# A change to a kernel

A Trainium2 kernel in raw Bass. Each change is traced through the code before it is run; then its result is given, and at the end why.

## The inputs

From the reference program:

~~~python
kernel_name = 'mk_sandwich_d1_jaxref_r4_b2c2d7'
_drawn_inputs = setup_inputs
def setup_inputs(seed: int=0):
    np.random.seed(seed)
    _w = jnp.asarray
    def _L0_attn_setup():
        import jax, jax.numpy as jnp
        import numpy as np
        import math
        B, T, D = (4, 1024, 512)
        H = 16
        HD = D // H
        L = 64
        K_TOP = 4
        key = jax.random.key(seed)
        ks = jax.random.split(key, 10)
        lim = 1.0 / math.sqrt(D)
        u = lambda k, shape: jax.random.uniform(k, shape, jnp.float32, -lim, lim)
        return {'hidden_states': jax.random.normal(ks[0], (B, T, D), jnp.float32), 'Wq': u(ks[1], (D, D)), 'bq': u(ks[2], (D,)), 'Wk': u(ks[3], (D, D)), 'bk': u(ks[4], (D,)), 'Wv': u(ks[5], (D, D)), 'bv': u(ks[6], (D,)), 'Wo': u(ks[7], (D, D)), 'bo': u(ks[8], (D,)), 'latent_keys': jax.random.normal(ks[9], (L, D), jnp.float32) * 0.1}
    _L0_attn_in = _L0_attn_setup()
    def _L0_ffn_setup():
        import jax, jax.numpy as jnp
        import numpy as np
        D_MODEL = 512
        D_EXPERT = 2048
        EPS = 1e-08
        def ternary_quant(w):
            scale = jnp.mean(jnp.abs(w)) + EPS
            q = jnp.clip(jnp.round(w / scale), -1.0, 1.0) * scale
            return w + jax.lax.stop_gradient(q - w)
        key = jax.random.key(seed)
        k_x, k_up, k_gate, k_down = jax.random.split(key, 4)
        std_in = 1.0 / np.sqrt(D_MODEL)
        std_exp = 1.0 / np.sqrt(D_EXPERT)
        return {'x': jax.random.normal(k_x, (4, 512, D_MODEL), dtype=jnp.float32), 'W_up': jax.random.normal(k_up, (D_EXPERT, D_MODEL), dtype=jnp.float32) * std_in, 'W_gate': jax.random.normal(k_gate, (D_EXPERT, D_MODEL), dtype=jnp.float32) * std_in, 'W_down': jax.random.normal(k_down, (D_MODEL, D_EXPERT), dtype=jnp.float32) * std_exp}
    _L0_ffn_in = _L0_ffn_setup()
    _d = {'L0_attn_hidden_states': _L0_attn_in['hidden_states'], 'L0_attn_Wq': _L0_attn_in['Wq'], 'L0_attn_bq': _L0_attn_in['bq'], 'L0_attn_Wk': _L0_attn_in['Wk'], 'L0_attn_bk': _L0_attn_in['bk'], 'L0_attn_Wv': _L0_attn_in['Wv'], 'L0_attn_bv': _L0_attn_in['bv'], 'L0_attn_Wo': _L0_attn_in['Wo'], 'L0_attn_bo': _L0_attn_in['bo'], 'L0_attn_latent_keys': _L0_attn_in['latent_keys'], 'L0_ffn_W_up': _L0_ffn_in['W_up'], 'L0_ffn_W_gate': _L0_ffn_in['W_gate'], 'L0_ffn_W_down': _L0_ffn_in['W_down']}
    _x0 = _d['L0_attn_hidden_states']
    _d['L0_attn_hidden_states'] = jax.random.normal(jax.random.fold_in(jax.random.key(seed), 1), (2, 2048, 512), dtype=_x0.dtype)
    del _x0
    return _d
def setup_inputs(seed=0):
    import zlib
    import numpy as np
    out = dict(_drawn_inputs(seed))
    spreads = {}
    factors = {'L0_attn_bq': 3.303}
    for name, (base, spread) in spreads.items():
        noise = np.random.default_rng([zlib.crc32(name.encode()), seed]).standard_normal(out[name].shape)
        drawn = base * np.exp(spread * noise) if base else spread * noise
        out[name] = jnp.asarray(drawn.astype(out[name].dtype))
    for name, factor in factors.items():
        out[name] = (out[name] * factor).astype(out[name].dtype)
    return out
~~~

## The kernel

This version passes the check below. Parts that the changes do not touch are left out, as marked.

~~~python
from contextlib import ExitStack
import concourse.bass as bass
from concourse import mybir
ALU = mybir.AluOpType
ACT = mybir.ActivationFunctionType
AX = mybir.AxisListType
F32 = mybir.dt.float32
F16 = mybir.dt.float16
U32 = mybir.dt.uint32
RMAX = bass.bass_isa.ReduceOp.max
RADD = bass.bass_isa.ReduceOp.add
P = 128
D = 512
KD = D // P
H = 16
HD = D // H
NL = 64
TOPK = 4
E = 2048
NE = E // P
TT = 4
CH = TT * P
# ... lines 23 to 31 left out
PROJ = AS / (XS * WS)
PS = 2.0 ** 11
# ... lines 34 to 85 stand in the diff
    NCH = x.shape[0] * x.shape[1] // CH
    with ExitStack() as ctx:
        def sb(name, shape, dt=F32):
            return ctx.enter_context(nc.sbuf_tensor(name, shape, dt))
        def sem(name):
            return ctx.enter_context(nc.semaphore(name))
# ... lines 92 to 97 left out
        wT = [[sb(f"w{w}_{s}", [P, KD, D], F16) for s in ("hi", "lo")] for w in ("q", "v", "o")]
        latL = [sb(f"latL_{s}", [P, KD, 4 * NL], F16) for s in ("hi", "lo")]
        latV = [sb(f"latV_{s}", [P, H // 2, 2 * HD], F16) for s in ("hi", "lo")]
        bo_b = sb("bo_b", [P, D])
        id32 = sb("id32", [P, P])
# ... lines 103 to 109 stand in the diff
        PT = sb("PT", [P, 2, 8, CH], F16)
        X1T = sb("X1T", [P, 2, KD, CH], F16)
        hT = sb("hT", [P, 2, NE, CH], F16)
        ugt = sb("ugt", [P, 4, CH])
# ... lines 114 to 120 stand in the diff
        mvy = sb("mvy", [P, 2, 2])
# ... lines 122 to 129 left out
        rs1 = sb("rs1", [P, TT])
        rsy = sb("rsy", [P, 2])
        rsx = sb("rsx", [P, 2])
        rsf = sb("rsf", [P, 2])
        rcf = sb("rcf", [P, 2])
        nb1 = sb("nb1", [P, TT])
        nbx = sb("nbx", [P, 2])
# ... lines 137 to 164 left out
        ring = ctx.enter_context(nc.psum_tensor("ring", [P, 4, CH], F32))
        PER = {}
        def csem(name, n):
            PER[name] = n
            return sem(name)
        x_in_loaded = csem("x_in_loaded", 16)
        x_res_loaded = [sem(f"x_res_loaded{t}") for t in range(TT)]
# ... lines 172 to 192 stand in the diff
        f_stats, f_mean, f_var, f_rstd, f_scale, f_bias, f_sum = (sem(f"f_{n}") for n in ("stats", "mean", "var", "rstd", "scale", "bias", "sum"))
# ... lines 194 to 199 stand in the diff
        mx_ready, mg_ready, ma_ready, sc_step, scales = (sem(n) for n in ("mx_ready", "mg_ready", "ma_ready", "sc_step", "scales"))
        wt_done, wt_hi, wt_lo = sem("wt_done"), sem("wt_hi"), sem("wt_lo")
        lat_done, lat_hi, lat_lo = sem("lat_done"), sem("lat_hi"), sem("lat_lo")
        asum_done, tot_ready, tota_ready, tern_step = (sem(n) for n in ("asum_done", "tot_ready", "tota_ready", "tern_step"))
# ... lines 204 to 210 stand in the diff
            if not isinstance(v, int) or v > 0:
                eng.wait_ge(s, v)
# ... lines 213 to 223 left out
        stages = [stage_hT, stage_mix, stage_hT]
# ... lines 225 to 227 left out
        ASUM_DVE = (4, 5, 6, 7)
# ... lines 229 to 231 left out
        xv = x.rearrange("b (c p t) d -> (b c) p t d", p=P, t=TT)
        ov = out.rearrange("b (c p t) d -> (b c) p t d", p=P, t=TT)
        def residual(is_last):
            return x_in if is_last else x1
# ... lines 236 to 240 left out
        def chunk(v, c):
            return v[c] if isinstance(c, int) else v[bass.ds(c, 1)].rearrange("a p t d -> (a p) t d")
# ... lines 243 to 249 left out
        WSCALE = (0, 2, 3)
# ... lines 251 to 290 stand in the diff
        @block.tensor
        def _(pe):
            def body(i, kind, att, ffn, nxt):
                plan = plans[kind]
                j = i - 1
                def bank_of(what, c, n):
                    bank, before = plan[(what, c, n)]
                    if before:
                        pk, pc, pn = before
# ... lines 300 to 317 stand in the diff
                        bank = bank_of("WT", 0, KD * w + m)
# ... lines 319 to 339 left out
                def project(w, bank, m, stop):
                    n = 0
# ... lines 342 to 354 stand in the diff
                def logits(t):
                    for b in range(2):
                        bank = bank_of("L", 0, 2 * t + b)
# ... lines 358 to 361 left out
                        for g in (2 * b, 2 * b + 1):
                            for n, (a, c) in enumerate(((0, 0), (0, 1), (1, 0))):
                                last = pe.matmul(ring[:, bank, (g % 2) * 256:(g % 2) * 256 + 256],
# ... lines 365 to 385 stand in the diff
                        for s in range(2):
                            last = pe.matmul(ring[64 * s:64 * s + 64, bank, :], latV[a][:, 2 * m + s, :],
                                             PT[:, c, 2 * m + s, :], start=False, stop=(n == 2), skip_group_check=True)
                    last.then_inc(vw_done, 1)
                def wo(t):
                    bank = bank_of("WO", 0, t)
                    if t == 0:
                        wait(pe, a_lo, i, KD, KD)
                    n = 0
                    for k in range(KD):
                        for a, b in ((0, 0), (0, 1), (1, 0)):
                            n += 1
                            last = pe.matmul(ring[:, bank, :], qaT[a][:, k, t * P:(t + 1) * P], wT[2][b][:, k, :],
                                             start=(n == 1), stop=(n == 3 * KD))
# ... lines 400 to 406 stand in the diff
                            for b in range(2):
                                last = pe.matmul(ug[:, 2 * (e % 2) + s, :], w[:, k, e * P:(e + 1) * P], X1T[:, b, k, :],
                                                 start=(k == 0 and b == 0), stop=(k == KD - 1 and b == 1))
                    last.then_inc(ug_done, 1)
                def down(t):
                    bank = bank_of("DN", -1, t)
                    for e in range(NE):
                        if t == 0:
                            wait(pe, h_lo, j, NE, e + 1)
                        for a in range(2):
                            last = pe.matmul(ring[:, bank, :], hT[:, a, e, t * P:(t + 1) * P], td[:, e, :],
                                             start=(e == 0 and a == 0), stop=(e == NE - 1 and a == 1))
# ... lines 419 to 497 stand in the diff
            def body(i, kind, att, ffn, nxt):
                plan = plans[kind]
                j = i - 1
                def blocks(what, c, n):
# ... lines 502 to 531 stand in the diff
                    for m in range(KD):
                        act.wait_ge(wt_done, KD * w + m + 1)
                        act.activation(wT[w][0][:, :, m * P:(m + 1) * P], blocks("WT", 0, KD * w + m), ACT.Copy,
                                       scale=up[:, WSCALE[w]:WSCALE[w] + 1]).then_inc(wt_hi, 1)
# ... lines 536 to 587 left out
                def exp4(t):
                    wait(act, d4_ready, i, TT, t + 1)
                    act.activation(d4[:, t % 2, :, :], d4[:, t % 2, :, :], ACT.Exp).then_inc(e4_ready, 1)
# ... lines 591 to 602 stand in the diff
                        wait(act, q_lo, i, KD, m + 3)
# ... lines 604 to 614 left out
                def hidden_hi(e):
# ... lines 616 to 618 left out
                    act.activation(hT[:, 0, e, :], ugt[:, 2 + e % 2, :], ACT.Copy).then_inc(h_hi, 1)
                def out_rows(t):
                    wait(act, f_sum, j, TT, t + 1)
# ... lines 622 to 633 stand in the diff
                if att:
                    for m in range(KD):
                        q(m)
                        if kind == "first" and m == 1:
                            abs_sum(2, 3)
# ... lines 639 to 667 stand in the diff
                        tanh(e)
# ... lines 669 to 672 left out
                    if e in (2, 4, 8, 12):
                        exp4((2, 4, 8, 12).index(e))
# ... lines 675 to 723 stand in the diff
        def _(pool):
            pool.memset(id32[:, :], 0.0).then_inc(id_zeroed, 1)
# ... lines 726 to 754 left out
            def body(i, kind, att, ffn, nxt):
# ... lines 756 to 762 left out
                def shift(t):
                    wait(pool, replaced, i, TT, t + 1)
                    buf = Lb[:, t % 2, :, 0:NL]
                    pool.tensor_tensor(buf, buf, v8[:, t % 2, :, 0:1].broadcast_to([P, H, NL]), ALU.subtract).then_inc(shifted, 1)
# ... lines 767 to 773 stand in the diff
                def hidden_lo(e):
                    wait(pool, h_hi, j, NE, e + 1)
                    pool.tensor_tensor(hT[:, 1, e, :], ugt[:, 2 + e % 2, :], hT[:, 0, e, :], ALU.subtract).then_inc(h_lo, 1)
# ... lines 777 to 836 left out
        def _(dve):
# ... lines 838 to 888 left out
            def body(i, kind, att, ffn, nxt):
                plan = plans[kind]
                j = i - 1
                def blocks(what, c, n):
                    return ring[:, plan[(what, c, n)][0], :].rearrange("p (k b) -> p k b", k=KD)
# ... lines 894 to 905 left out
                def ln1_biases(c):
                    wait(dve, ln1_rstd, i + c, 1, 1)
                    dve.scalar_tensor_tensor(out=nb1[:, :], in0=mv1[:, :, 0], scalar=-1.0, in1=rs1[:, :],
# ... lines 909 to 916 stand in the diff
                        dve.scalar_tensor_tensor(out=wT[w][1][:, :, m * P:(m + 1) * P], in0=blocks("WT", 0, KD * w + m),
# ... lines 918 to 929 left out
                def latV_lo():
                    dve.wait_ge(lat_hi, 2)
                    for hh in range(2):
                        rows = slice(NL * hh, NL * hh + NL)
                        last = dve.scalar_tensor_tensor(out=latV[1][rows, :, hh * HD:(hh + 1) * HD],
                                                        in0=latr[rows, :].rearrange("p (j h d) -> p j h d", h=2, d=HD)[:, :, hh, :],
                                                        scalar=up[rows, 2:3], in1=latV[0][rows, :, hh * HD:(hh + 1) * HD],
                                                        op0=ALU.mult, op1=ALU.subtract)
# ... lines 938 to 945 stand in the diff
                                             in1=ug[:, 2 * (e % 2), :], op0=ALU.add, op1=ALU.mult).then_inc(t1_ready, 1)
                    wait(dve, t1_ready, j, NE, e + 1)
                    wait(dve, h_lo, j, NE, e - 1)
# ... lines 949 to 979 left out
                def select(t):
                    wait(dve, e_ready, i, TT, t + 1)
# ... lines 982 to 994 stand in the diff
                    dve.bn_stats(stf[:, s, :], ring[:, plan[("DN", -1, t)][0], :]).then_inc(f_stats, 1)
                    wait(dve, f_stats, j, TT, t + 1)
                    dve.sem_inc(own_wait, 1)
                    dve.bn_aggr(mvf[:, s, :], stf[:, s, :]).then_inc(f_mean, 1)
                    wait(dve, f_mean, j, TT, t + 1)
                    dve.tensor_scalar(vaf[:, s:s + 1], mvf[:, s, 1:2], cf[:, 1:2], cf[:, 1:2], ALU.mult, ALU.mult).then_inc(f_varc, 1)
                    wait(dve, f_varc, j, TT, t + 1)
                    dve.tensor_scalar(vaf[:, s:s + 1], vaf[:, s:s + 1], EPS, None, ALU.add).then_inc(f_var, 1)
# ... lines 1003 to 1012 left out
                    dve.scalar_tensor_tensor(out=buf, in0=ring[:, plan[("DN", -1, t)][0], :], scalar=rcf[:, s:s + 1], in1=buf, op0=ALU.mult, op1=ALU.add).then_inc(f_sum, 1)
# ... lines 1014 to 1020 left out
                    dve.scalar_tensor_tensor(out=row[:, s, :], in0=ring[:, plan[("WO", 0, t)][0], :], scalar=clo[:, 1:2],
                                             in1=bo_b[:, :], op0=ALU.mult, op1=ALU.add).then_inc(y_ready, 1)
# ... lines 1023 to 1038 left out
                    dve.tensor_scalar((nby_last if kind == "last" else nby)[:, t:t + 1], mvy[:, s, 0:1], rsy[:, s:s + 1], -1.0, ALU.mult, ALU.mult)
# ... lines 1040 to 1079 left out
                if kind == "first":
                    tern_total(0)
                    tern_scale_of(0)
                    after = {0: [(maxes, 0, 0), (maxes, 0, 1), (slots, 0), (replace, 0, 0), (replace, 0, 1)],
# ... lines 1084 to 1103 stand in the diff
                    y_c(3)
# ... lines 1105 to 1115 stand in the diff
                        hidden(e)
# ... lines 1117 to 1139 stand in the diff
                    y_b(0)
# ... lines 1141 to 1149 stand in the diff
                if att:
# ... lines 1151 to 1182 left out
~~~

## The check

Each version is built for the chip and then run in the instruction-level simulator with its race detector on. The run must end, and the outputs must be finite and agree with the reference within bounds. A version can fail by a data race, a semaphore race, a deadlock, NaN or inf, wrong values, a read of memory that it has not written, or a refusal by the build. The simulator fills memory that was never written with NaN and refuses most reads of bytes that still belong to an earlier tile.

## Change 1, to the kernel above

~~~diff
--- before.py
+++ after.py
@@ -34,52 +34,40 @@
 HS = 2.0 ** -26
 TINY = 2.0 ** -100
 def pe_order(kind):
-    att, ffn, nxt = kind != "tail", kind != "first", kind in ("first", "mid")
+    att, ffn = kind != "tail", kind != "first"
     o = []
     if kind == "first":
-        o += [("S1", 0, t) for t in range(TT)] + [("WT", 0, n) for n in range(KD)]
+        o += [("WT", 0, n) for n in range(KD)]
     if att:
         o += [("Q", 0, m) for m in range(KD)]
-    if ffn and att:
-        o += [("T2", -1, 2), ("T2", -1, 3)]
-    if att:
         o += [("L", 0, n) for n in range(4)]
         if kind == "first":
             o += [("WT", 0, n) for n in range(KD, 3 * KD)]
-        for t in range(TT - 1):
-            o += [("PT", 0, 2 * t), ("PT", 0, 2 * t + 1)]
-            if t < 2:
-                o += [("L", 0, 2 * t + 4), ("L", 0, 2 * t + 5)]
+        o += [("L", 0, n) for n in range(4, 8)]
     if ffn:
-        o += [("DN", -1, 0)]
-    if att:
-        o += [("PT", 0, 6), ("PT", 0, 7)]
-    if ffn:
-        o += [("DN", -1, 1)]
+        o += [("DN", -1, 0), ("DN", -1, 1)]
     if att:
         o += [("VW", 0, m) for m in range(KD)]
-    if nxt:
-        o += [("S1", 1, 0), ("S1", 1, 1)]
     if ffn:
         o += [("DN", -1, 2)]
-    if kind == "last":
-        o += [("WO", 0, t) for t in range(TT)] + [("T2", 0, 0), ("T2", 0, 1), ("DN", -1, 3), ("T2", 0, 2), ("T2", 0, 3)]
-        return o
     if att:
         o += [("WO", 0, 0), ("WO", 0, 1)]
-    if nxt:
-        o += [("S1", 1, 2), ("S1", 1, 3)]
+    if kind == "last":
+        return o + [("WO", 0, 2), ("WO", 0, 3), ("DN", -1, 3)]
     if ffn:
         o += [("DN", -1, 3)]
     if att:
-        o += [("WO", 0, 2), ("WO", 0, 3), ("T2", 0, 0), ("T2", 0, 1)]
+        o += [("WO", 0, 2), ("WO", 0, 3)]
     return o
 def ring_plan(kind):
     if kind == "first":
         seq = pe_order(kind)
         shift = -len(seq) % 4
         return {job: ((n + shift) % 4, seq[n - 4] if n >= 4 else None) for n, job in enumerate(seq)}
-    before = [(w, c - 1, n) for w, c, n in pe_order("first" if kind == "mid" else "mid" if kind == "last" else "last")[-4:]]
+    if kind == "tail":
+        before = [(w, c - 1, n) for w, c, n in pe_order("last")[-4:]]
+    else:
+        before = [("WO", -1, 1), ("WO", -1, 2), ("WO", -1, 2), ("WO", -1, 3)]
     seq = before + pe_order(kind)
     return {seq[n]: (n % 4, seq[n - 4]) for n in range(4, len(seq))}
 def build(nc, x, Wq, bq, Wv, bv, Wo, bo, lat, Wu, Wg, Wd, out):
@@ -103,7 +91,7 @@
         id16 = sb("id16", [P, P], F16)
         x_in = sb("x_in", [P, TT, D])
         x1 = sb("x1", [P, TT, D])
-        xT = [sb(f"xT_{s}", [P, KD, CH], F16) for s in ("hi", "lo")]
+        XT = sb("XT", [P, 2, KD, CH], F16)
         qaT = [sb(f"qaT_{s}", [P, KD, CH], F16) for s in ("hi", "lo")]
         Lb = sb("Lb", [P, 2, H, LW])
         Lr = sb("Lr", [P, H, LW])
@@ -114,7 +102,8 @@
         p32 = sb("p32", [P, 2, CH])
         Pb = p32[:, :, :].rearrange("p a b -> p (a b)")
         row = sb("row", [P, 2, D])
-        xn = sb("xn", [P, 2, D])
+        xn = sb("xn", [P, D])
+        halves = sb("halves", [P, 2, 2 * D], F16)
         mv1 = sb("mv1", [P, TT, 2])
         st1 = sb("st1", [P, TT, 6])
         sty = sb("sty", [P, 2, 6])
@@ -172,21 +161,21 @@
         out_stored = [sem(f"out_stored{t}") for t in range(TT)]
         ln1_stats, ln1_mean, ln1_var, ln1_rstd, ln1_bias = (sem(f"ln1_{n}") for n in ("stats", "mean", "var", "rstd", "bias"))
         xn1_ready = sem("xn1_ready")
-        s1_done, x_hi, x_lo = sem("s1_done"), sem("x_hi"), sem("x_lo")
+        x_hi, x_lo, x_t = sem("x_hi"), sem("x_lo"), [sem(f"x_t{s}") for s in range(2)]
         q_done, q32_ready, q_hi, q_lo = sem("q_done"), sem("q32_ready"), sem("q_hi"), sem("q_lo")
         l_done, l_ready = sem("l_done"), sem("l_ready")
         top8, v8_ready, d4_ready, e4_ready = sem("top8"), sem("v8_ready"), sem("d4_ready"), sem("e4_ready")
         sum_ready, recip_ready = sem("sum_ready"), sem("recip_ready")
         replaced, shifted, e_ready = sem("replaced"), sem("shifted"), sem("e_ready")
         p_raw, p_ready = sem("p_raw"), sem("p_ready")
-        pt_done, pt_hi, pt_lo = sem("pt_done"), sem("pt_hi"), sem("pt_lo")
+        p_hi, p_lo, p_t = sem("p_hi"), sem("p_lo"), sem("p_t")
         vw_done, a32_ready, a_hi, a_lo = sem("vw_done"), sem("a32_ready"), sem("a_hi"), sem("a_lo")
         wo_done, y_ready = sem("wo_done"), sem("y_ready")
         y_stats, y_mean, y_var, y_rstd = (sem(f"y_{n}") for n in ("stats", "mean", "var", "rstd"))
         x1_ready = sem("x1_ready")
         ln2_stats, ln2_mean, ln2_var, ln2_rstd, ln2_bias = (sem(f"ln2_{n}") for n in ("stats", "mean", "var", "rstd", "bias"))
         xn2_ready = sem("xn2_ready")
-        t2_done, x1_hi, x1_lo = sem("t2_done"), sem("x1_hi"), sem("x1_lo")
+        x1_hi, x1_lo, x1_t = sem("x1_hi"), sem("x1_lo"), [sem(f"x1_t{s}") for s in range(2)]
         ug_done, tanh_ready, t1_ready, h32_ready = sem("ug_done"), sem("tanh_ready"), sem("t1_ready"), sem("h32_ready")
         h_hi, h_lo = sem("h_hi"), sem("h_lo")
         dn_done = sem("dn_done")
@@ -194,6 +183,7 @@
         f_varc = sem("f_varc")
         out_ready = sem("out_ready")
         own_wait = sem("own_wait")
+        own_wait_sp = sem("own_wait_sp")
         aw_loaded = [sem(f"aw_loaded{n}") for n in range(7)]
         w_loaded = [sem(f"w_loaded{n}") for n in range(24)]
         zeroed, id_zeroed, consts, idents = sem("zeroed"), sem("id_zeroed"), sem("consts"), sem("idents")
@@ -204,7 +194,7 @@
         tern_scale = sem("tern_scale")
         own_below, own_asum = sem("own_below"), sem("own_asum")
         below_ready, tern_ready, tp_done, tp_evicted = (sem(n) for n in ("below_ready", "tern_ready", "tp_done", "tp_evicted"))
-        FREED = {"S1": (x_lo, TT), "Q": (q32_ready, KD), "T2": (x1_lo, TT), "L": (l_ready, 8), "PT": (pt_lo, 8),
+        FREED = {"Q": (q32_ready, KD), "L": (l_ready, 8),
                  "DN": (f_sum, TT), "WT": (wt_lo, 3 * KD), "VW": (a32_ready, KD), "WO": (y_ready, TT)}
         def wait(eng, s, c, per, n):
             v = c * per + max(n, 0)
@@ -251,40 +241,98 @@
         block = ctx.enter_context(nc.Block())
         @block.sync
         def _(sp):
-            def load_ffn(w, W):
+            def load_ffn(w, W, *pieces):
                 v = W.rearrange("(q r p) d -> q p r d", p=P, r=2)
-                for q in range(8):
+                for q in pieces:
                     sp.dma_start(stages[w][q].rearrange("p (r d) -> p r d", r=2), v[q]).then_inc(w_loaded[8 * w + q], 16)
+            def transpose_rows(dst, t, done):
+                sp.dma_start_transpose(dst[:, :, :, t * P:(t + 1) * P].rearrange("p s k t -> p (s k) t"),
+                                       halves[:, t % 2, :]).then_inc(done[t % 2], 16)
             sp.dma_start(x_in[:, :, :], xv[0]).then_inc(x_in_loaded, 16)
             sp.dma_start(raw_a[0].rearrange("p (m d) -> p m d", m=KD), Wq.rearrange("(m p) d -> p m d", p=P)).then_inc(aw_loaded[0], 16)
             for s in range(2):
                 sp.dma_start(latr[NL * s:NL * s + NL, :], lat).then_inc(aw_loaded[3], 16)
             sp.dma_start(bqc[:, :], bq.rearrange("(m p) -> p m", p=P), allow_slow_non_contiguous=True).then_inc(aw_loaded[4], 16)
-            load_ffn(0, Wu)
+            load_ffn(0, Wu, 0, 1, 2, 3)
+            for t in range(TT):
+                sp.wait_ge(x_lo, t + 1)
+                transpose_rows(XT, t, x_t)
+            load_ffn(0, Wu, 4, 5, 6, 7)
             sp.dma_start(bvc[:, :], bv.rearrange("(m p) -> p m", p=P), allow_slow_non_contiguous=True).then_inc(aw_loaded[5], 16)
             sp.dma_start(raw_a[1].rearrange("p (m d) -> p m d", m=KD), Wv.rearrange("(m p) d -> p m d", p=P)).then_inc(aw_loaded[1], 16)
             sp.dma_start(raw_a[2].rearrange("p (m d) -> p m d", m=KD), Wo.rearrange("(m p) d -> p m d", p=P)).then_inc(aw_loaded[2], 16)
-            load_ffn(1, Wg)
+            load_ffn(1, Wg, *range(8))
             sp.dma_start(bo_b[:, :], bo.rearrange("(a d) -> a d", a=1).broadcast_to([P, D])).then_inc(aw_loaded[6], 16)
             def body(i, kind, att, ffn, nxt):
+                def s1(t):
+                    wait(sp, x_lo, i + 1, TT, t + 1)
+                    sp.sem_inc(own_wait_sp, 1)
+                    wait(sp, vw_done, i, KD, KD)
+                    sp.sem_inc(own_wait_sp, 1)
+                    transpose_rows(XT, t, x_t)
+                def t2(c, t):
+                    wait(sp, x1_lo, i + c, TT, t + 1)
+                    sp.sem_inc(own_wait_sp, 1)
+                    wait(sp, ug_done, i + c, NE, 0)
+                    sp.sem_inc(own_wait_sp, 1)
+                    transpose_rows(X1T, t, x1_t)
+                def pt(t):
+                    wait(sp, p_lo, i, TT, t + 1)
+                    sp.sem_inc(own_wait_sp, 1)
+                    wait(sp, vw_done, i, KD, 0)
+                    sp.sem_inc(own_wait_sp, 1)
+                    sp.dma_start_transpose(PT[:, :, :, t * P:(t + 1) * P].rearrange("p s k t -> p (s k) t"),
+                                           halves[:, :, :].rearrange("p s d -> p (s d)")).then_inc(p_t, 16)
+                def out(t):
+                    wait(sp, out_ready, i - 1, TT, t + 1)
+                    sp.dma_start(chunk(ov, i - 1)[:, t, :], residual(kind == "tail")[:, t, :]).then_inc(out_stored[t], 16)
+                    if nxt:
+                        wait(sp, out_stored[t], i, 16, 0)
+                        sp.dma_start(x1[:, t, :], chunk(xv, i)[:, t, :]).then_inc(x_res_loaded[t], 16)
+                def down_piece(q):
+                    sp.wait_ge(tern_ready, q + 1)
+                    sp.dma_start(stages[2][q], Wd.rearrange("(a p) (b e) -> a b p e", p=P, b=2)[q // 2, q % 2]).then_inc(w_loaded[16 + q], 16)
+                if ffn and att:
+                    t2(-1, 2)
+                    t2(-1, 3)
                 if nxt:
                     wait(sp, xn1_ready, i, TT, TT)
                     sp.dma_start(x_in[:, :, :], chunk(xv, i + 1)).then_inc(x_in_loaded, 16)
                 if kind == "first":
-                    v = Wd.rearrange("(a p) (b e) -> a b p e", p=P, b=2)
-                    for q in range(8):
-                        sp.wait_ge(tern_ready, q + 1)
-                        sp.dma_start(stages[2][q], v[q // 2, q % 2]).then_inc(w_loaded[16 + q], 16)
+                    for q in range(6):
+                        down_piece(q)
+                    pt(0)
+                    down_piece(6)
+                    down_piece(7)
+                    pt(1)
+                    pt(2)
+                    pt(3)
                     sp.wait_ge(tp_done, 16)
                     for t in range(TT):
                         sp.dma_start(x1[:, t, :], xv[0, :, t, :]).then_inc(x_res_loaded[t], 16)
+                elif att:
+                    for t in range(TT):
+                        pt(t)
                 if ffn:
-                    for t in range(TT):
-                        wait(sp, out_ready, i - 1, TT, t + 1)
-                        sp.dma_start(chunk(ov, i - 1)[:, t, :], residual(kind == "tail")[:, t, :]).then_inc(out_stored[t], 16)
-                        if nxt:
-                            wait(sp, out_stored[t], i, 16, 0)
-                            sp.dma_start(x1[:, t, :], chunk(xv, i)[:, t, :]).then_inc(x_res_loaded[t], 16)
+                    out(0)
+                    out(1)
+                if nxt:
+                    s1(0)
+                    s1(1)
+                if ffn:
+                    out(2)
+                if nxt:
+                    s1(2)
+                    s1(3)
+                if ffn and kind != "last":
+                    out(3)
+                if att:
+                    t2(0, 0)
+                    t2(0, 1)
+                if kind == "last":
+                    t2(0, 2)
+                    t2(0, 3)
+                    out(3)
             bodies(sp, body)
             for t in range(TT):
                 sp.wait_ge(out_stored[t], 16 * NCH)
@@ -300,18 +348,6 @@
                         s, per = FREED[pk]
                         wait(pe, s, i + pc, per, pn + 1)
                     return bank
-                def transposed_rows(bank, t):
-                    for k in range(KD):
-                        last = pe.transpose(ring[:, bank, k * P:(k + 1) * P], xn[:, t % 2, k * P:(k + 1) * P], id32[:, :])
-                    return last
-                def s1(c, t):
-                    bank = bank_of("S1", c, t)
-                    wait(pe, xn1_ready, i + c, TT, t + 1)
-                    transposed_rows(bank, t).then_inc(s1_done, 1)
-                def t2(c, t):
-                    bank = bank_of("T2", c, t)
-                    wait(pe, xn2_ready, i + c, TT, t + 1)
-                    transposed_rows(bank, t).then_inc(t2_done, 1)
                 def weights(w):
                     pe.wait_ge(aw_loaded[w], 16)
                     for m in range(KD):
@@ -342,13 +378,14 @@
                     for k in range(KD):
                         for a, b in ((0, 0), (0, 1), (1, 0)):
                             n += 1
-                            last = pe.matmul(ring[:, bank, :], wT[w][a][:, k, m * P:(m + 1) * P], xT[b][:, k, :],
+                            last = pe.matmul(ring[:, bank, :], wT[w][a][:, k, m * P:(m + 1) * P], XT[:, b, k, :],
                                              start=(n == 1), stop=(stop and n == 3 * KD), skip_group_check=not stop)
                     return last
                 def q(m):
                     bank = bank_of("Q", 0, m)
                     if m == 0:
-                        wait(pe, x_lo, i, TT, TT)
+                        for s in range(2):
+                            wait(pe, x_t[s], i, 32, 32)
                         if kind == "first":
                             pe.wait_ge(wt_lo, KD)
                     project(0, bank, m, True).then_inc(q_done, 1)
@@ -365,21 +402,13 @@
                                                  qaT[a][:, g, t * P:(t + 1) * P], latL[c][:, g, :],
                                                  start=(n == 0), stop=(n == 2))
                         last.then_inc(l_done, 1)
-                def pt(t):
-                    wait(pe, p_ready, i, TT, t + 1)
-                    for b in range(2):
-                        bank = bank_of("PT", 0, 2 * t + b)
-                        for k in range(4):
-                            h = 8 * b + 2 * k
-                            last = pe.transpose(ring[:, bank, k * P:(k + 1) * P], Pb[:, h * NL:(h + 2) * NL], id32[:, :])
-                        last.then_inc(pt_done, 1)
                 def vw(m):
                     bank = bank_of("VW", 0, m)
                     if m == 0 and kind == "first":
                         pe.wait_ge(wt_lo, 3 * KD)
                     project(1, bank, m, False)
                     if m == 0:
-                        wait(pe, pt_lo, i, 8, 8)
+                        wait(pe, p_t, i, 16 * TT, 16 * TT)
                         if kind == "first":
                             pe.wait_ge(lat_lo, 2)
                     for n, (a, c) in enumerate(((0, 0), (0, 1), (1, 0))):
@@ -400,7 +429,8 @@
                     last.then_inc(wo_done, 1)
                 def upgate(e):
                     if e == 0:
-                        wait(pe, x1_lo, j, TT, TT)
+                        for s in range(2):
+                            wait(pe, x1_t[s], j, 32, 32)
                     wait(pe, h32_ready, j, NE, e - 1)
                     for s, w in ((0, tu), (1, tg)):
                         for k in range(KD):
@@ -419,79 +449,45 @@
                     last.then_inc(dn_done, 1)
                 if kind == "first":
                     pe.wait_ge(idents, 1)
-                    for t in range(TT):
-                        s1(0, t)
                     weights(0)
                     latents()
                 if att:
                     for m in range(KD):
                         q(m)
-                if ffn and att:
-                    t2(-1, 2)
-                    t2(-1, 3)
-                if att:
                     logits(0)
                     logits(1)
                 if kind == "first":
                     weights(1)
-                    after = {1: [(weights, 2)], 5: [(pt, 0), (logits, 2)], 8: [(pt, 1), (logits, 3)], 11: [(pt, 2)], 14: [(pt, 3)], 15: [(vw, 0)],
+                    after = {1: [(weights, 2)], 5: [(logits, 2)], 8: [(logits, 3)], 15: [(vw, 0)],
                              17: [(vw, 1)], 19: [(vw, 2)], 21: [(vw, 3)],
-                             23: [(s1, 1, 0), (s1, 1, 1), (wo, 0), (wo, 1), (s1, 1, 2), (s1, 1, 3), (wo, 2), (wo, 3),
-                                  (t2, 0, 0), (t2, 0, 1)]}
+                             23: [(wo, 0), (wo, 1), (wo, 2), (wo, 3)]}
                     for n in range(24):
                         ternary(n)
                         for f, *a in after.get(n, ()):
                             f(*a)
                     return
                 for e in range(NE):
-                    if ffn:
-                        upgate(e)
-                    if not att:
-                        continue
-                    if e == 5:
-                        pt(0)
+                    upgate(e)
+                    if att and e == 5:
                         logits(2)
-                    if e == 9:
-                        pt(1)
+                    if att and e == 9:
                         logits(3)
-                    if e == 13:
-                        pt(2)
-                if ffn:
-                    down(0)
-                if att:
-                    pt(3)
-                if ffn:
-                    down(1)
+                down(0)
+                down(1)
                 if att:
                     for m in range(KD):
                         vw(m)
-                if nxt:
-                    s1(1, 0)
-                    s1(1, 1)
-                if ffn:
-                    down(2)
-                if kind == "last":
-                    for t in range(TT):
-                        wo(t)
-                    t2(0, 0)
-                    t2(0, 1)
-                    down(3)
-                    t2(0, 2)
-                    t2(0, 3)
-                    return
+                down(2)
                 if att:
                     wo(0)
                     wo(1)
-                if nxt:
-                    s1(1, 2)
-                    s1(1, 3)
-                if ffn:
-                    down(3)
-                if att:
+                if kind == "last":
                     wo(2)
                     wo(3)
-                    t2(0, 0)
-                    t2(0, 1)
+                down(3)
+                if nxt:
+                    wo(2)
+                    wo(3)
             bodies(pe, body)
         @block.scalar
         def _(act):
@@ -502,30 +498,38 @@
                     return ring[:, plan[(what, c, n)][0], :].rearrange("p (k b) -> p k b", k=KD)
                 def s1_rows(c, t):
                     wait(act, ln1_bias, i + c, 1, 1)
+                    if t:
+                        wait(act, x_lo, i + c, TT, t)
+                    elif kind == "first":
+                        wait(act, x_lo, c, TT, 0)
+                    else:
+                        wait(act, x1_lo, i - 1, TT, TT)
+                    act.activation(xn[:, :], x_in[:, t, :], ACT.Identity, scale=rs1[:, t:t + 1],
+                                   bias=nb1[:, t:t + 1]).then_inc(xn1_ready, 1)
+                    wait(act, xn1_ready, i + c, TT, t + 1)
                     if t < 2:
-                        wait(act, t2_done, i + c - 2, TT, t + 3)
+                        wait(act, p_t, i + c, 16 * TT, 0)
                     else:
-                        wait(act, s1_done, i + c, TT, t - 1)
-                    act.activation(xn[:, t % 2, :], x_in[:, t, :], ACT.Identity, scale=rs1[:, t:t + 1],
-                                   bias=nb1[:, t:t + 1]).then_inc(xn1_ready, 1)
-                def s1_hi(c, t):
-                    wait(act, s1_done, i + c, TT, t + 1)
-                    wait(act, vw_done, i + c, KD, 0)
-                    act.activation(xT[0][:, :, t * P:(t + 1) * P], blocks("S1", c, t), ACT.Copy).then_inc(x_hi, 1)
+                        wait(act, x_t[t % 2], i + c, 32, 16)
+                    act.activation(halves[:, t % 2, 0:D], xn[:, :], ACT.Copy).then_inc(x_hi, 1)
                 def t2_rows(c, t):
                     wait(act, ln2_bias, i + c, TT, t + 1)
+                    if t:
+                        wait(act, x1_lo, i + c, TT, t)
+                    elif nxt:
+                        wait(act, x_lo, i + 1, TT, TT)
+                    else:
+                        wait(act, x1_lo, i - 1, TT, TT)
+                    act.activation(xn[:, :], residual(kind == "last" and c == 0)[:, t, :], ACT.Identity, scale=rsx[:, t % 2:t % 2 + 1],
+                                   bias=nbx[:, t % 2:t % 2 + 1]).then_inc(xn2_ready, 1)
+                    wait(act, xn2_ready, i + c, TT, t + 1)
                     if t >= 2:
-                        wait(act, t2_done, i + c, TT, t - 1)
+                        wait(act, x1_t[t % 2], i + c, 32, 16)
                     elif nxt:
-                        wait(act, s1_done, i + 1, TT, t + 3)
+                        wait(act, x_t[t % 2], i + 1, 32, 32)
                     else:
-                        wait(act, t2_done, i - 1, TT, t + 3)
-                    act.activation(xn[:, t % 2, :], residual(kind == "last" and c == 0)[:, t, :], ACT.Identity, scale=rsx[:, t % 2:t % 2 + 1],
-                                   bias=nbx[:, t % 2:t % 2 + 1]).then_inc(xn2_ready, 1)
-                def t2_hi(c, t):
-                    wait(act, t2_done, i + c, TT, t + 1)
-                    wait(act, ug_done, i + c, NE, 0)
-                    act.activation(X1T[:, 0, :, t * P:(t + 1) * P], blocks("T2", c, t), ACT.Copy).then_inc(x1_hi, 1)
+                        wait(act, p_t, i, 16 * TT, 16 * TT)
+                    act.activation(halves[:, t % 2, 0:D], xn[:, :], ACT.Copy).then_inc(x1_hi, 1)
                 def weights_hi(w):
                     if w < 2:
                         act.wait_ge(scales, w + 1)
@@ -591,12 +595,16 @@
                 def exps(t):
                     wait(act, shifted, i, TT, t + 1)
                     act.activation(Lb[:, t % 2, :, 0:NL], Lb[:, t % 2, :, 0:NL], ACT.Exp).then_inc(e_ready, 1)
-                def pt(t):
-                    for b in range(2):
-                        wait(act, pt_done, i, 8, 2 * t + b + 1)
-                        wait(act, vw_done, i, KD, 0)
-                        act.activation(PT[:, 0, 4 * b:4 * b + 4, t * P:(t + 1) * P], blocks("PT", 0, 2 * t + b),
-                                       ACT.Copy, scale=PS).then_inc(pt_hi, 1)
+                def probs_hi(t):
+                    wait(act, p_ready, i, TT, t + 1)
+                    if t:
+                        wait(act, p_t, i, 16 * TT, 16 * t)
+                    for s in range(2):
+                        if t == 0 and ffn:
+                            wait(act, x1_t[s], i - 1, 32, 32)
+                        elif t == 0:
+                            wait(act, x_t[s], i, 32, 32)
+                    act.activation(halves[:, 0, :], Pb, ACT.Copy, scale=PS).then_inc(p_hi, 1)
                 def vw(m):
                     wait(act, vw_done, i, KD, m + 1)
                     if m < 2:
@@ -622,12 +630,8 @@
                     buf = residual(kind == "tail")[:, t, :]
                     act.activation(buf, buf, ACT.Identity, bias=nbf[:, t % 2:t % 2 + 1]).then_inc(out_ready, 1)
                 if kind == "first":
-                    s1_rows(0, 0)
-                    s1_rows(0, 1)
                     for t in range(TT):
-                        s1_hi(0, t)
-                        if t < 2:
-                            s1_rows(0, t + 2)
+                        s1_rows(0, t)
                     weights_hi(0)
                     latL_hi()
                     abs_sum(0, 1)
@@ -639,29 +643,23 @@
                         if ffn and m == 1:
                             t2_rows(-1, 2)
                             t2_rows(-1, 3)
-                if ffn and att:
-                    t2_hi(-1, 2)
-                    t2_hi(-1, 3)
                 if att:
                     logits(0)
                     logits(1)
                 if kind == "first":
                     weights_hi(1)
                     after = {0: [(exp4, 0), (abs_sum, 8)], 1: [(exps, 0), (abs_sum, 9)], 2: [(abs_sum, 10, 11), (weights_hi, 2), (latV_hi,)],
-                             3: [(abs_sum, 12, 13)], 4: [(abs_sum, 14, 15)], 5: [(exp4, 1)], 6: [(pt, 0), (logits, 2), (exps, 1)],
-                             8: [(exp4, 2), (abs_sum, 16, 17)], 9: [(pt, 1), (logits, 3), (exps, 2), (abs_sum, 18, 19)],
-                             10: [(abs_sum, 20, 21)], 11: [(exp4, 3), (abs_sum, 22, 23)], 12: [(pt, 2), (exps, 3)],
-                             15: [(pt, 3)], 16: [(vw, 0)], 18: [(vw, 1), (s1_rows, 1, 0)], 20: [(vw, 2), (s1_rows, 1, 1)],
+                             3: [(abs_sum, 12, 13)], 4: [(abs_sum, 14, 15)], 5: [(probs_hi, 0), (exp4, 1)], 6: [(logits, 2), (exps, 1)],
+                             8: [(exp4, 2), (abs_sum, 16, 17)], 9: [(probs_hi, 1), (logits, 3), (exps, 2), (abs_sum, 18, 19)],
+                             10: [(abs_sum, 20, 21)], 11: [(exp4, 3), (abs_sum, 22, 23)], 12: [(probs_hi, 2), (exps, 3)],
+                             15: [(probs_hi, 3)], 16: [(vw, 0)], 18: [(vw, 1), (s1_rows, 1, 0)], 20: [(vw, 2), (s1_rows, 1, 1)],
                              22: [(vw, 3)],
-                             24: [(s1_hi, 1, 0), (s1_rows, 1, 2), (s1_hi, 1, 1), (s1_rows, 1, 3), (s1_hi, 1, 2), (s1_hi, 1, 3),
-                                  (t2_rows, 0, 0), (t2_rows, 0, 1)]}
+                             24: [(s1_rows, 1, 2), (s1_rows, 1, 3), (t2_rows, 0, 0), (t2_rows, 0, 1)]}
                     for n in range(25):
                         if n:
                             evict_ternary(n - 1)
                         for f, *a in after.get(n, ()):
                             f(*a)
-                    t2_hi(0, 0)
-                    t2_hi(0, 1)
                     return
                 for e in range(NE):
                     if ffn:
@@ -675,49 +673,40 @@
                     if e in (3, 6, 10, 14):
                         exps((3, 6, 10, 14).index(e))
                     if e == 5:
-                        pt(0)
+                        probs_hi(0)
                         logits(2)
                     if e == 9:
-                        pt(1)
+                        probs_hi(1)
                         logits(3)
                     if e == 13:
-                        pt(2)
+                        probs_hi(2)
                 if ffn:
                     hidden_hi(NE - 1)
+                if att:
+                    probs_hi(3)
+                if ffn:
+                    out_rows(0)
                 if nxt:
                     s1_rows(1, 0)
                     s1_rows(1, 1)
                 if ffn:
-                    out_rows(0)
-                if att:
-                    pt(3)
-                if ffn:
                     out_rows(1)
                 if att:
                     for m in range(KD):
                         vw(m)
-                if nxt:
-                    s1_hi(1, 0)
-                    s1_rows(1, 2)
-                    s1_hi(1, 1)
-                    s1_rows(1, 3)
                 if ffn:
                     out_rows(2)
                 if nxt:
-                    s1_hi(1, 2)
-                    s1_hi(1, 3)
+                    s1_rows(1, 2)
+                    s1_rows(1, 3)
                 if kind != "last":
                     out_rows(3)
                 if att:
                     t2_rows(0, 0)
                     t2_rows(0, 1)
-                    t2_hi(0, 0)
-                    t2_hi(0, 1)
                 if kind == "last":
                     t2_rows(0, 2)
                     t2_rows(0, 3)
-                    t2_hi(0, 2)
-                    t2_hi(0, 3)
                     out_rows(3)
             bodies(act, body)
         @block.gpsimd
@@ -767,7 +756,7 @@
                 def normalise(t):
                     wait(pool, recip_ready, i, TT, t + 1)
                     wait(pool, p_raw, i, TT, t + 1)
-                    wait(pool, pt_done, i, 8, 2 * t)
+                    wait(pool, p_lo, i, TT, t)
                     pool.tensor_tensor(Pb.rearrange("p (h l) -> p h l", h=H), Lb[:, t % 2, :, 0:NL],
                                        r4[:, t % 2, :].rearrange("p (h a) -> p h a", a=1).broadcast_to([P, H, NL]),
                                        ALU.mult).then_inc(p_ready, 1)
@@ -909,8 +898,7 @@
                                              op0=ALU.mult, op1=ALU.mult).then_inc(ln1_bias, 1)
                 def s1_lo(c, t):
                     wait(dve, x_hi, i + c, TT, t + 1)
-                    dve.tensor_tensor(xT[1][:, :, t * P:(t + 1) * P], blocks("S1", c, t),
-                                      xT[0][:, :, t * P:(t + 1) * P], ALU.subtract).then_inc(x_lo, 1)
+                    dve.tensor_tensor(halves[:, t % 2, D:2 * D], xn[:, :], halves[:, t % 2, 0:D], ALU.subtract).then_inc(x_lo, 1)
                 def weights_lo(w):
                     for m in range(KD):
                         dve.wait_ge(wt_hi, KD * w + m + 1)
@@ -938,8 +926,7 @@
                     last.then_inc(lat_lo, 1)
                 def t2_lo(c, t):
                     wait(dve, x1_hi, i + c, TT, t + 1)
-                    dve.tensor_tensor(X1T[:, 1, :, t * P:(t + 1) * P], blocks("T2", c, t),
-                                      X1T[:, 0, :, t * P:(t + 1) * P], ALU.subtract).then_inc(x1_lo, 1)
+                    dve.tensor_tensor(halves[:, t % 2, D:2 * D], xn[:, :], halves[:, t % 2, 0:D], ALU.subtract).then_inc(x1_lo, 1)
                 def hidden(e):
                     wait(dve, tanh_ready, j, NE, e + 1)
                     dve.scalar_tensor_tensor(out=ugt[:, e % 2, :], in0=ugt[:, e % 2, :], scalar=1.0,
@@ -982,13 +969,10 @@
                     buf = Lb[:, t % 2, :, 0:NL]
                     dve.scalar_tensor_tensor(out=buf, in0=Lr[:, :, 0:NL], scalar=HIT, in1=buf,
                                              op0=ALU.is_equal, op1=ALU.mult).then_inc(p_raw, 1)
-                def pt_low(t):
-                    for b in range(2):
-                        wait(dve, pt_hi, i, 8, 2 * t + b + 1)
-                        dve.scalar_tensor_tensor(out=PT[:, 1, 4 * b:4 * b + 4, t * P:(t + 1) * P],
-                                                 in0=blocks("PT", 0, 2 * t + b), scalar=PS,
-                                                 in1=PT[:, 0, 4 * b:4 * b + 4, t * P:(t + 1) * P],
-                                                 op0=ALU.mult, op1=ALU.subtract).then_inc(pt_lo, 1)
+                def probs_lo(t):
+                    wait(dve, p_hi, i, TT, t + 1)
+                    dve.scalar_tensor_tensor(out=halves[:, 1, :], in0=Pb, scalar=PS, in1=halves[:, 0, :],
+                                             op0=ALU.mult, op1=ALU.subtract).then_inc(p_lo, 1)
                 def f_a(t):
                     s = t % 2
                     wait(dve, dn_done, j, TT, t + 1)
@@ -1084,20 +1068,19 @@
                              1: [(weights_lo, 1)],
                              2: [(maxes, 1, 0), (sums, 0), (select, 0)], 3: [(weights_lo, 2), (latV_lo,), (maxes, 1, 1), (slots, 1)],
                              4: [(replace, 1, 0), (replace, 1, 1)], 5: [(tern_total, 1)],
-                             6: [(pt_low, 0), (maxes, 2, 0), (maxes, 2, 1), (sums, 1), (select, 1), (slots, 2)],
+                             6: [(probs_lo, 0), (maxes, 2, 0), (maxes, 2, 1), (sums, 1), (select, 1), (slots, 2)],
                              7: [(replace, 2, 0), (replace, 2, 1), (tern_scale_of, 1)],
-                             9: [(pt_low, 1), (maxes, 3, 0), (maxes, 3, 1), (sums, 2), (select, 2), (slots, 3)],
-                             10: [(replace, 3, 0), (replace, 3, 1)], 12: [(pt_low, 2), (sums, 3), (select, 3)],
-                             13: [(tern_total, 2)], 14: [(ln1_stat, 1)], 15: [(pt_low, 3), (tern_scale_of, 2), (ln1_biases, 1)],
-                             23: [(s1_lo, 1, 0), (s1_lo, 1, 1), (y_a, 0), (y_a, 1), (s1_lo, 1, 2), (s1_lo, 1, 3),
-                                  (y_b, 0), (y_b, 1), (y_c, 0), (y_c, 1), (y_a, 2), (y_a, 3)]}
+                             9: [(probs_lo, 1), (maxes, 3, 0), (maxes, 3, 1), (sums, 2), (select, 2), (slots, 3)],
+                             10: [(replace, 3, 0), (replace, 3, 1)], 12: [(probs_lo, 2), (sums, 3), (select, 3)],
+                             13: [(tern_total, 2)], 14: [(ln1_stat, 1)], 15: [(probs_lo, 3), (tern_scale_of, 2), (ln1_biases, 1)],
+                             19: [(s1_lo, 1, 0)], 21: [(s1_lo, 1, 1)],
+                             23: [(y_a, 0), (y_a, 1), (s1_lo, 1, 2), (s1_lo, 1, 3),
+                                  (y_b, 0), (y_b, 1), (y_c, 0), (y_c, 1), (t2_lo, 0, 0), (t2_lo, 0, 1), (y_a, 2), (y_a, 3)]}
                     for n in range(24):
                         ternarise(n)
                         for f, *a in after.get(n, ()):
                             f(*a)
                     ffn_scales()
-                    t2_lo(0, 0)
-                    t2_lo(0, 1)
                     y_b(2)
                     y_b(3)
                     y_c(2)
@@ -1105,11 +1088,11 @@
                     return
                 AFTER = {0: [(maxes, 0, 0)], 1: [(maxes, 0, 1), (slots, 0), (replace, 0, 0)],
                          2: [(replace, 0, 1), (maxes, 1, 0)], 3: [(sums, 0), (select, 0), (maxes, 1, 1), (slots, 1)],
-                         4: [(replace, 1, 0)], 5: [(replace, 1, 1), (pt_low, 0)],
+                         4: [(replace, 1, 0)], 5: [(replace, 1, 1), (probs_lo, 0)],
                          6: [(sums, 1), (select, 1), (maxes, 2, 0)], 7: [(maxes, 2, 1), (slots, 2)],
-                         8: [(replace, 2, 0)], 9: [(replace, 2, 1), (pt_low, 1)],
+                         8: [(replace, 2, 0)], 9: [(replace, 2, 1), (probs_lo, 1)],
                          10: [(sums, 2), (select, 2)], 11: [(maxes, 3, 0), (maxes, 3, 1), (slots, 3)],
-                         12: [(replace, 3, 0)], 13: [(replace, 3, 1), (pt_low, 2)],
+                         12: [(replace, 3, 0)], 13: [(replace, 3, 1), (probs_lo, 2)],
                          14: [(sums, 3), (select, 3)], 15: []}
                 for e in range(NE):
                     if ffn:
@@ -1117,23 +1100,25 @@
                     if att:
                         for f, *a in AFTER[e]:
                             f(*a)
+                if att:
+                    probs_lo(3)
                 if nxt:
                     ln1_stat(1)
                     ln1_biases(1)
                 if ffn:
                     f_a(0)
                     f_b(0)
-                if att:
-                    pt_low(3)
-                if ffn:
-                    f_a(1)
-                    f_b(1)
                 if nxt:
                     s1_lo(1, 0)
                     s1_lo(1, 1)
                 if ffn:
+                    f_a(1)
+                    f_b(1)
                     f_a(2)
                     f_b(2)
+                if nxt:
+                    s1_lo(1, 2)
+                    s1_lo(1, 3)
                 if att:
                     y_a(0)
                     y_a(1)
@@ -1141,9 +1126,6 @@
                     y_b(1)
                     y_c(0)
                     y_c(1)
-                if nxt:
-                    s1_lo(1, 2)
-                    s1_lo(1, 3)
                 if kind != "last":
                     f_a(3)
                     f_b(3)
~~~

### Trace

1. Hunks in order.
   - `pe_order`/`ring_plan`: jobs S1, T2 and PT leave the ring. `before` is hand-written for mid and last.
   - Buffers: `xT` pair becomes `XT [P,2,KD,CH]`; `xn` drops to `[P,D]`; `halves [P,2,1024]` fp16 is new.
   - Semaphores: `x_t[2]`, `x1_t[2]`, `p_t`, `p_hi`, `p_lo`, `own_wait_sp` are new. `s1_done`, `t2_done`, `pt_done`, `pt_hi`, `pt_lo` go, and `FREED` shrinks.
   - SP: Wu load split, `s1`, `t2`, `pt` as DMA transposes, `out` and `down_piece` reordered.
   - PE: transposes removed, new waits in `q`, `vw`, `upgate`.
   - ACT: `*_rows` also write the hi half; `probs_hi`. Pool: `normalise` waits `p_lo`. DVE: `s1_lo`, `t2_lo`, `probs_lo` write lo halves; the schedule moves.

2. Ring, first: WT0-3, Q0-3, L0-3, WT4-11, L4-7, VW0-3, WO0-3 is 32 jobs, shift 0, so WO0..3 end in banks 0..3. The PE body issues the same order. Mid has 24 jobs: DN0,1 in banks 0,1; VW0-3 in 2,3,0,1; DN2 in 2; WO0 in 3; WO1 in 0; DN3 in 1; WO2 in 2; WO3 in 3.

3. Does the fixed `before` cover both predecessors? After first the banks hold WO0,WO1,WO2,WO3 and the waits name WO1,WO2,WO2,WO3, each equal or later in the `y_ready` count. After mid they hold WO1,DN3,WO2,WO3. Bank 1 waits for WO2's `y_ready` while DN3 is freed by `f_sum`. Both come from DVE, a strict FIFO, and `f_b(3)` is printed ahead of the remaining rows; the line of `y_a(2)` in mid is left out. Last ends WO1,WO2,WO3,DN3, and tail takes exactly those.

4. Transpose layout. `halves[:, t%2, :]` is 128 x 1024, which gives 8 blocks of 128 x 128 at `XT[:, s, k, t*P:]`. The stride of s is KD*CH, four times that of k, so `(s k)` merges. For PT, 2048 columns give 16 blocks; block k holds heads 2k and 2k+1, where the old code had 4b+k for h=8b+2k. Scale `PS` is on both halves. Dtype is two bytes, destination SBUF, issuer SP, all meeting the constraints of the Trainium skill's page "DMA: Bandwidth & Descriptors". That page also warns that two transposing streams corrupt each other; all printed transposes are issued from SP, one stream.

5. `xn` is single now. s1 row t waits `x_lo` = t of its chunk, so the DVE read of row t-1 is over. Row 0 in first, c=1, waits `x_lo>=4`; in mid it waits `x1_lo` through t2 row 3 of chunk i-1. t2 row 0 waits `x_lo` of chunk i+1 complete (nxt) or `x1_lo` of i-1 complete (last). t2(-1,2) waits `x1_lo` = 2 in its chunk. The Copy that reads `xn` follows a wait on `xn1_ready`/`xn2_ready`. All users are chained.

6. `halves` against DMAs still reading it. s1 rows 0,1 wait `p_t` = 64(i+c); rows 2,3 wait `x_t[t%2]` = 32(i+c)+16. t2 rows 0,1 wait `x_t` full for i+1, or `p_t` full in last. t2 rows 2,3 wait `x1_t` +16. `probs_hi(0)` waits both `x1_t` full, or both `x_t` at 32 in first; `probs_hi(t)` waits 16t. Each lo write follows its hi through `x_hi`, `x1_hi` or `p_hi`.

7. Can two DMAs feed one semaphore at once? The same skill page warns that in-flight DMAs sharing one can meet a wait early. Transposes t and t+2 share `x_t[t%2]`, but t+2 needs `x_lo`, which needs the ACT wait at +16. For `p_t`, `probs_hi(t)` waits 16t before the next can start. Only one transpose is ever in flight per semaphore.

8. Transposed destinations. `XT` is overwritten after `vw_done` = 4(i+1), and VW is its last reader. `PT` waits `vw_done` = 4i. `X1T` waits `ug_done` = 16(i+c); body i brings that to 16i, so chunk i-1's reads are over. Pb: `normalise(t)` waits `p_lo` = t, after both readers.

9. Does the first body stall? SP issues pieces 0..3, then waits `x_lo` 1..4 before pieces 4..7. ACT needs only pieces 0..3 early (`abs_sum(0, 1)`, `abs_sum(2, 3)`). `ASUM_DVE` is 4..7; whether DVE sums them after `s1_lo(0, t)` is in a left-out line.

10. Later in first: pieces 0..5 need `tern_ready` 6, then `pt(0)` needs `p_lo` 1 from DVE step 6, fed by ACT step 5 and select(0) of step 2. ACT step 9 needs `p_t` 16. Pieces 6,7 need `tern_ready` 8, before `abs_sum(22, 23)` at ACT 11. `pt(3)` needs DVE 15 and releases PE `vw(0)` at 15. ACT 18 row (1,0) is met by DVE 19, and ACT 20 waits `x_lo` 5. ACT 24 row (1,2) needs SP `s1(0)`, after `vw_done` 4. No ring closes.

11. Mid. ACT order: probs_hi(3), out_rows(0), s1 rows 0,1, out_rows(1), vw, out_rows(2), rows 2,3, out_rows(3), t2 rows. DVE: probs_lo(3), f 0, s1_lo 0,1, f 1, f 2, s1_lo 2,3, y, f 3. PE VW2 and VW3 wait `f_sum` 1 and 2, both reachable; f 2 needs DN2, whose bank needs ACT `vw(0)`, ahead of out_rows(2). SP out(1) needs out_rows(1), which needs no SP transpose later than pt. Each wait is met by an earlier item.

12. t2 rows now need DVE in between: row (0,1) waits `x1_lo` of row 0, and row (-1,3) waits row (-1,2). Could DVE sit on something ACT has not reached? In first, `t2_lo(0, 0)` and `(0, 1)` stand before `y_a(2)`. In mid and last those calls are in left-out lines, so no cycle is shown. In last, SP `out(3)` comes after the four `t2`, matching ACT.

13. Weight staging: the `x1` reload still follows `tp_done` 16, and `X1T` transposes come later on SP. `PT` was already written in the first body from ternary step 6. Unchanged stage lines cannot name `xT`.

14. Space: `xn` loses 2 KiB and `halves` adds 4 KiB, net 2 KiB. The total cannot be formed from the printed lines, and it looks full. Semaphores grow by a few.

15. Tail waits `x1_t` at 32*7+32 = 256, reached by the four `t2` of last. Numerics are the same hi/lo splits.

16. Weighing: no printed line yields a fault. The riskiest new access is the overwrite of `halves` while a transpose may read it, closed by `wait(act, x_t[t % 2], i + c, 32, 16)` and its siblings. What remains is a deadlock through unseen DVE order, or SBUF space. The forecast is that the version should pass.

Verdict before the run: it passes the check (chance of passing: 73 in 100).

### Result

The version passed the check.

## Why change 1 passed

A near version failed with a data race:

~~~text
PsumBankConflict: PSUM bank conflict (core 0): PE WRITE(ring) and the earlier DVE READ(ring) both use PSUM bank 4, partitions 0-31, and nothing orders them: the earlier instruction is DVE instruction #552 and engine PE is only synchronized with DVE instructions through #548.
[cut]
~~~

From that version to this one:

~~~diff
--- before.py
+++ after.py
@@ -65,5 +65,8 @@
         shift = -len(seq) % 4
         return {job: ((n + shift) % 4, seq[n - 4] if n >= 4 else None) for n, job in enumerate(seq)}
-    before = [(w, c - 1, n) for w, c, n in pe_order("first" if kind == "mid" else "mid" if kind == "last" else "last")[-4:]]
+    if kind == "tail":
+        before = [(w, c - 1, n) for w, c, n in pe_order("last")[-4:]]
+    else:
+        before = [("WO", -1, 1), ("WO", -1, 2), ("WO", -1, 2), ("WO", -1, 3)]
     seq = before + pe_order(kind)
     return {seq[n]: (n % 4, seq[n - 4]) for n in range(4, len(seq))}
~~~

The easiest place to break is the PSUM ring handover between chunks. One mid plan must serve a mid body that follows first and one that follows another mid.

By the job lists, first leaves WO0, WO1, WO2, WO3 in ring banks 0 to 3. Mid leaves WO1, DN3, WO2, WO3.

The near version built mid's `before` from `pe_order("first")[-4:]`. After a mid body, Q0 then waited only for WO0's `y_ready` before writing bank 0, whose last reader is WO1's evacuation.

The message reports such a gap: PE writes `ring` while synchronised with DVE only through #548, and DVE read #552 is unordered. It does not name the jobs. Q0 against WO1 is likely, if its bank 4 is ring bank 0.

The passing line is `before = [("WO", -1, 1), ("WO", -1, 2), ("WO", -1, 2), ("WO", -1, 3)]`. It waits for `y_ready` +2, +3, +3, +4, which covers every WO of both predecessors. DN3 in bank 1 is covered through DVE's queue order, provided `f_b(3)` precedes `y_a(2)`; mid's call of `y_a(2)` is left out.

The rule, from the code and the message, is that a bank's next PE write must be ordered after the last DVE or ACT read of that bank in the same quadrant. The PSUM page of the Trainium skill makes an overlap of two engines in one bank and quadrant a hardware error.

The trace in hindsight. The forecast was right. Step 3 decided it: it compared the fixed `before` with both predecessors. The recounts hold: 32 jobs in first, 24 in mid, net 2 KiB of growth, `x1_t` at 256. 

Step 16 put the greatest risk in `halves`, while the near version broke at the handover of step 3. That is a ranking, not a false count.

Step 3's DN3 order, step 9's placement of the DVE sums and step 12's `t2_lo` calls rested on left-out lines. Step 14's "it looks full" was a guess. The pass settles those doubts for the build and simulator: space sufficed, and no deadlock or race was reported. Behaviour on a chip is not run.

To carry over. When jobs leave a rotating PSUM ring and one plan serves several predecessor bodies, list the last job in each bank for every predecessor, and check that the first wait on that bank covers the latest reader in all of them.
